# A change to a kernel

A Trainium2 kernel in raw Bass. Each change is traced through the code before it is run; then its result is given, and at the end why.

## The inputs

From the reference program:

~~~python
kernel_name = 'mk_gnn_resnorm_d2_gnn_r16_fe69d6'
_drawn_inputs = setup_inputs
def setup_inputs(seed: int=0):
    np.random.seed(seed)
    _w = jnp.asarray
    def _rec_inputs():
        import jax
        import jax.numpy as jnp
        _gk = jax.random.key(seed)
        x = -0.0004402 + 1 * jax.random.normal(jax.random.fold_in(_gk, 1), (6250, 16), jnp.float32)
        src = jax.random.randint(jax.random.fold_in(_gk, 2), (200000,), 0, 6250, jnp.int32)
        dst = jax.random.randint(jax.random.fold_in(_gk, 3), (200000,), 0, 6250, jnp.int32)
        _o = jnp.argsort(dst, stable=True)
        src = src[_o]
        dst = dst[_o]
        edge_attr_16 = -3.57403e-05 + 0.999761 * jax.random.normal(jax.random.fold_in(_gk, 12), (200000, 16), jnp.float32)
        return (x, src, dst, edge_attr_16)
    x, src, dst, edge_attr_16 = _rec_inputs()
    def _L0_gnn_setup():
        import jax, jax.numpy as jnp
        import numpy as np
        N_NODES = 1875
        N_EDGES = 18750
        IN_FEATS = 16
        OUT_FEATS = 16
        EDGE_DIM = 16
        key = jax.random.key(seed)
        ks = jax.random.split(key, 8)
        feat = jax.random.normal(ks[0], (N_NODES, IN_FEATS), dtype=jnp.float32)
        efeat = jax.random.normal(ks[1], (N_EDGES, EDGE_DIM), dtype=jnp.float32)
        W_msg = jax.random.normal(ks[2], (EDGE_DIM, IN_FEATS * OUT_FEATS), dtype=jnp.float32) * 0.1
        b_msg = jnp.zeros((IN_FEATS * OUT_FEATS,), dtype=jnp.float32)
        W_attn = jax.random.normal(ks[3], (EDGE_DIM, IN_FEATS * OUT_FEATS), dtype=jnp.float32) * 0.1
        b_attn = jnp.zeros((IN_FEATS * OUT_FEATS,), dtype=jnp.float32)
        src = jax.random.randint(ks[4], (N_EDGES,), 0, N_NODES, dtype=jnp.int32)
        dst = jax.random.randint(ks[5], (N_EDGES,), 0, N_NODES, dtype=jnp.int32)
        return {'feat': feat, 'efeat': efeat, 'W_msg': W_msg, 'b_msg': b_msg, 'W_attn': W_attn, 'b_attn': b_attn, 'src': src, 'dst': dst}
    _L0_gnn_all = _L0_gnn_setup()
    _L0_gnn_in = {k: v for k, v in _L0_gnn_all.items() if k in ('W_msg', 'b_msg', 'W_attn', 'b_attn')}
    del _L0_gnn_all
    def _L1_gnn_setup():
        import jax, jax.numpy as jnp
        import numpy as np
        N_NODES = 6250
        N_EDGES = 200000
        D_FEAT = 16
        key = jax.random.key(seed)
        k1, k2, k3 = jax.random.split(key, 3)
        x = jax.random.normal(k1, (N_NODES, D_FEAT), dtype=jnp.float32)
        edge_index = jax.random.randint(k2, (2, N_EDGES), 0, N_NODES, dtype=jnp.int64)
        edge_attr = jax.random.normal(k3, (N_EDGES, D_FEAT), dtype=jnp.float32)
        return {'x': x, 'edge_index': edge_index, 'edge_attr': edge_attr}
    _L1_gnn_all = _L1_gnn_setup()
    _L1_gnn_in = {k: v for k, v in _L1_gnn_all.items() if k in ()}
    del _L1_gnn_all
    return {'x': x, 'src': src, 'dst': dst, 'edge_attr_16': edge_attr_16, 'L0_gnn_W_msg': _L0_gnn_in['W_msg'], 'L0_gnn_b_msg': _L0_gnn_in['b_msg'], 'L0_gnn_W_attn': _L0_gnn_in['W_attn'], 'L0_gnn_b_attn': _L0_gnn_in['b_attn']}
def setup_inputs(seed=0):
    import zlib
    import numpy as np
    out = dict(_drawn_inputs(seed))
    spreads = {'L0_gnn_b_msg': (0.0, 0.1), 'L0_gnn_b_attn': (0.0, 0.1)}
    factors = {}
    for name, (base, spread) in spreads.items():
        noise = np.random.default_rng([zlib.crc32(name.encode()), seed]).standard_normal(out[name].shape)
        drawn = base * np.exp(spread * noise) if base else spread * noise
        out[name] = jnp.asarray(drawn.astype(out[name].dtype))
    for name, factor in factors.items():
        out[name] = (out[name] * factor).astype(out[name].dtype)
    return out
~~~

## The kernel

This version passes the check below. Parts that the changes do not touch are left out, as marked.

~~~python
import concourse.bass as bass
from concourse import mybir
from contextlib import ExitStack
import math
N = 6250
E = 200000
L = 8
NC = 49
NP = 128 * NC
EB = 512
NB = 391
EC = 1563
# ... lines 13 to 24 left out
K = 100
# ... lines 26 to 31 left out
def plan(upto):
    done, t = [-5, -1], 0
    while len(done) < NQ:
        if upto(t + 1) >= min(CH * (len(done) + 1), EC):
            done.append(t)
# ... lines 37 to 39 left out
    return upto, {t: q for q, t in enumerate(done)}, cover
# ... lines 41 to 56 left out
WLO = max(h - 32 * c for c, h in enumerate(HALF))
# ... lines 58 to 60 left out
PART = [sum(c >= x for x in CUTC[1:3]) for c in range(NC + 1)]
BY_ACT = [c for c in range(1, NC + 1) if c % 5 in (2, 4)]
BY_DVE = [c for c in range(1, NC + 1) if c not in BY_ACT]
def sizes(d):
    return min((s for s in ([8] * e + [6] * f for e in range(9) for f in range(4)) if sum(s) == d), key=len)
GRP, FIRST, LAST = [], [], []
for k in range(NC):
    FIRST.append(len(GRP))
    for a, n in enumerate(sizes(DEG[k])):
        GRP.append((k, sum(sizes(DEG[k])[:a]), n, a))
    LAST.append(len(GRP) - 1)
NGR = len(GRP)
PAIR, FROM = [], []
for g in range(NGR):
    FROM.append(len(PAIR))
    PAIR += [(g, 2 * x) for x in range(GRP[g][2] // 2)]
FROM.append(len(PAIR))
RING = 64
AT, OLD, at, held = [], [], 0, []
for g in range(NGR):
    n = GRP[g][2]
    if at + n > RING:
        at = 0
    over = [h for h, lo, m in held if lo < at + n and at < lo + m]
    held = [(h, lo, m) for h, lo, m in held if h not in over] + [(g, at, n)]
    AT.append(at)
    OLD.append(max(over) if over else None)
    at += n
STEPS, MADE, USED, p, c = [], {}, {}, 0, 0
while c < NGR:
    i = len(STEPS)
    cons = c if MADE.get(LAST[GRP[c][0]], i) < i else None
    spare = cons is not None and p < NGR and i % 12 == 6 and c + 1 < NGR and p > LAST[GRP[c + 1][0]]
    prod = p if not spare and p < NGR and (OLD[p] is None or USED.get(OLD[p], i) <= i - 2) else None
    STEPS.append((prod, cons))
    if prod is not None:
        MADE[p] = i
        p += 1
    if cons is not None:
        USED[c] = i
        c += 1
CUTS = [(0, 16), (16, 32), (32, RK1)]
FR = 112
FAT, FOLD, at, held = [], [], 0, []
for g in range(NGR):
    k, n = GRP[g][0], GRP[g][2]
    if at + n > FR:
        at = 0
    over = [h for h, lo, m in held if lo < at + n and at < lo + m] + [LAST[k - 4]] * (k >= 4)
    held = [(h, lo, m) for h, lo, m in held if h not in over] + [(g, at, n)]
    FAT.append(at)
    FOLD.append(max(over) if over else None)
    at += n
SEGS = [[g] for g in range(LAST[0] + 1)]
for g in range(LAST[0] + 1, NGR):
    if GRP[g][0] < NC - 1 and g > FIRST[GRP[g][0]] and FAT[g] > FAT[g - 1]:
        SEGS[-1].append(g)
# ... lines 118 to 123 stand in the diff
ADDS = [c for p, c in STEPS[-8:] if p is None]
def KEPT(n):
    return (n + 1) // 2
def gnn_kernel(nc, xt, dst, src, ea, eat, es, wc, cst, cst2, out):
    f32, bf16, i32 = mybir.dt.float32, mybir.dt.bfloat16, mybir.dt.int32
    ALU, ACT, AX = mybir.AluOpType, mybir.ActivationFunctionType, mybir.AxisListType
    RECD = nc.dram_tensor("rec_d", [EP, RW], i32, kind="Internal").ap()
    RTD = nc.dram_tensor("rt_d", [NR, 4], f32, kind="Internal").ap()
    NIDD = nc.dram_tensor("nid_d", [NR + 2], f32, kind="Internal").ap()
    E0D = nc.dram_tensor("e0_d", [NR], f32, kind="Internal").ap()
    CND = nc.dram_tensor("cn_d", [NR], f32, kind="Internal").ap()
    MKD = nc.dram_tensor("mk_d", [RC, MW], f32, kind="Internal").ap()
    FLD = nc.dram_tensor("fl_d", [2, RC], f32, kind="Internal").ap()
    FLGD = nc.dram_tensor("flg_d", [RC, L * 128], bf16, kind="Internal").ap()
    YD = nc.dram_tensor("y_d", [NP, 32], f32, kind="Internal").ap()
    DTD = nc.dram_tensor("dt_d", [ZROW + 1, DW], f32, kind="Internal").ap()
    ctx = ExitStack()
    with ctx:
        def sb(name, shape, dt=f32):
            return ctx.enter_context(nc.sbuf_tensor(name, shape, dt))
        def sem(name):
            return ctx.enter_context(nc.semaphore(name))
        AR = sb("AR", [128, ARENA])
        def arena(lowest=0):
            used = [lowest]
            def take(shape, dt=f32):
                size = math.prod(shape[1:])
                words = size // 2 if dt == bf16 else size
                lo = used[0]
                used[0] += words + words % 2
                assert used[0] <= ARENA, used[0]
                x = AR[0:shape[0], lo:lo + words]
                x = x if dt == f32 else x.bitcast(dt)
                dims = "abcd"[:len(shape) - 1]
                if len(shape) > 2:
                    x = x.rearrange(f"p ({' '.join(dims)}) -> p {' '.join(dims)}", **dict(zip(dims, shape[1:])))
                return x
            return take
        gen, reg = arena(), arena()
        prep = arena(ARENA - 25496)
        CUM = prep([128, HB, RK1])
        KI = prep([128, RK1], i32)
        OHK = prep([128, RK1, NC])
        RH = prep([128, RK1, 2, NC])
        OHQ = prep([128, RK1, 128])
        ONES = prep([128, 128])
        FB = prep([128, NB])
        JK = prep([128, 512])
        WF = prep([17, 512])
        WD = prep([17, 512])
        FLW = prep([1, 512], bf16)
        WH = prep([17, 3, 512], bf16)
        WSQ = prep([17, 512])
        BK = prep([128, EB])
        WRUN = [prep([128, hi - lo]) for lo, hi in zip(RUNLO, RUNHI)]
        FI, FF = WRUN[1][0:1, 0:NB].bitcast(i32), WRUN[2][0:1, 0:NB]
# ... lines 180 to 190 left out
        KEY, KT, HOT = (prep([128, CAND]) for _ in range(3))
        KM, EC0 = (prep([128, 1]) for _ in range(2))
# ... lines 193 to 211 left out
        IDB = sb("IDB", [128, 128], bf16)
# ... lines 213 to 263 left out
        WS = sb("WS", [K, 512], bf16)
# ... lines 265 to 269 left out
        LT = sb("LT", [K, 3, L * 128], bf16)
# ... lines 271 to 304 left out
        XE = reg([128, 17 * sum(xtop)], i32)
        RM = reg([128, max(DEG), 16])
        XP = reg([128, roff[1] + max(DEG[1::2]), K], bf16)
# ... lines 308 to 338 left out
        PTB = ctx.enter_context(nc.psum_tensor("PTB", [128, L * 128], bf16))
# ... lines 340 to 349 left out
        names = """d_cs d_f d_w d_w2 d_sr d_i0 d_ini d_sc0 d_rl d_s1 d_tl d_mkd d_out d_xn d_fl d_fg d_lr d_fx
            v_hm v_ev v_x1 v_x3 v_tot v_id v_hist v_perm v_tab v_low v_M v_sa v_ln v_p v_pc v_q v_blk v_q0 v_e0 v_c a_c d_b0 d_wr d_c2 v_srch v_rr v_tr v_rb v_w v_gi
            v_mult v_tree v_rmax v_scan v_gm v_sub v_ex v_fx v_e v_var v_fin
            p_f p_o p_x p_y p_t p_T p_W p_mT p_S p_MB p_sum p_lr p_fx p_hist p_perm p_g
            a_w a_T a_exp a_mc a_dn a_z a_u a_r a_m a_ex a_fx
            g_m g_b d_sc d_x a_sq p_sq p_c p_v v_nrm a_x a_p a_out d_y d_yl d_yz v_xm d_xg v_ys d_ou v_ad""".split()
        S = {n: sem(n) for n in names}
# ... lines 357 to 367 left out
        d_h0 = [sem(f"d_h0_{a}") for a in range(LAST[0] + 1)]
        d_hl = [sem(f"d_hl{a}") for a in range(LAST[NC - 1] - FIRST[NC - 1] + 1)]
# ... lines 370 to 383 left out
        def hg_sem(g):
            k, j0, n, a = GRP[g]
            return d_h0[a] if k == 0 else d_hl[a] if k == NC - 1 else d_h[k % 4]
        def hg_count(g):
            k, j0, n, a = GRP[g]
            if k in (0, NC - 1):
                return 16 * min(n, CAPS[k] - j0)
            return 16 * sum(CAPS[x] for x in range(1, k + 1) if x % 4 == k % 4)
        def em(g, lo=0, hi=None):
            hi = GRP[g][2] if hi is None else hi
            return EMR[:, 512 * (AT[g] + lo):512 * (AT[g] + hi)]
        def feat(g, lo=0, hi=None):
            k, j0, n, a = GRP[g]
            hi = n if hi is None else hi
# ... lines 398 to 401 left out
        def part(k, lo, hi):
            return XP[:, roff[k % 2]:roff[k % 2] + DEG[k], lo:hi]
# ... lines 404 to 409 left out
        def _(sp):
# ... lines 411 to 429 left out
            for k, part in enumerate((0, 0, 0, 1, 1, 2)):
                sp.dma_start(WS[16 * k:16 * k + 16, :], WH[0:16, part, :]).then_inc(S["d_w2"], 16)
# ... lines 432 to 448 left out
            def general():
# ... lines 450 to 486 left out
                def copies(t):
                    if t >= 3:
                        sp.wait_ge(S["p_W"], 4 * (t - 3) + 4)
# ... lines 490 to 540 left out
        def _(g):
# ... lines 542 to 567 left out
            def gather(k, h):
                j0, n = GRP[h][1:3]
                for j in range(j0, min(j0 + n, CAPS[k])):
                    at = xoff[k % 3] + 17 * j
                    node = SRC0[:, j:j + 1] if k == 0 else XE[:, at:at + 1]
                    g.indirect_dma_start(feat(h, j - j0, j - j0 + 1), None, xt,
# ... lines 574 to 581 left out
            for h in range(1, LAST[0] + 1):
# ... lines 583 to 587 left out
            def regular():
                def runs_of(k):
                    if k >= 3:
# ... lines 591 to 593 left out
                        for h in range(FIRST[k - 3], LAST[k - 3] + 1):
                            g.wait_ge(hg_sem(h), hg_count(h))
                    edges_of(k, E0I[:, k:k + 1])
                def feats(k):
                    g.wait_ge(d_xe[k % 3], 16 * (k // 3 + 1))
                    for h in range(FIRST[k] + (k == 1), LAST[k] + 1):
                        if FOLD[h] is not None:
                            g.wait_ge(S["v_mult"], FROM[FOLD[h] + 1])
# ... lines 602 to 622 left out
                def norm(lo, hi):
# ... lines 624 to 637 left out
                    for _ in range(3):
# ... lines 639 to 648 left out
                for b, (lo, hi) in enumerate(BATCH):
# ... lines 650 to 662 left out
            def general():
# ... lines 664 to 714 left out
                def rows(t, cover):
# ... lines 716 to 718 left out
                    if t >= 4:
                        g.wait_ge(S["p_T"], t - 3)
                        g.wait_ge(S["v_hm"], t - 3)
                        g.wait_ge(S["v_ev"], t - 3)
                    g.indirect_dma_start(REC[:, t % 4, :].bitcast(i32), None, RECD,
                                         bass.IndirectOffsetOnAxis(ap=E0[:, t:t + 1], axis=0)).then_inc(d_rec[t % 4], 16)
                def gathers(t, nt, pace):
                    if t + 3 < nt:
                        rows(t + 3, pace[2])
                    feats(pace[0](t), pace[0](t + 1))
                rows(0, FULL[2])
                rows(1, FULL[2])
                rows(2, FULL[2])
                runs(gathers, lambda nt: None)
                g.wait_ge(S["v_gi"], 1)
                g.wait_ge(S["d_fx"], 16)
                g.wait_ge(S["d_ini"], 32)
                for c in range(NC):
                    q = c // GC
                    if c % GC == 0 and q >= 2:
                        g.wait_ge(S["v_e"], 5 * (q - 2) + 5)
                        g.wait_ge(S["a_r"], 2 * (q - 2) + 2)
                    g.indirect_dma_start(DTT[:, q % 2, c % GC, :], None, DTD,
                                         bass.IndirectOffsetOnAxis(ap=GI[:, c:c + 1], axis=0)).then_inc(d_dt[q % 2], 16)
            fork(g, regular, general)
        @block.scalar
        def _(a):
            a.wait_ge(S["d_w"], 16)
            a.activation(WH[:, 0, :], WF[:, :], ACT.Copy).then_inc(S["a_w"], 1)
            a.wait_ge(S["v_w"], 1)
            a.activation(WH[:, 1, :], WD[:, :], ACT.Copy).then_inc(S["a_w"], 1)
            a.activation(WSQ[:, :], WF[:, :], ACT.Square).then_inc(S["a_sq"], 1)
            a.wait_ge(S["d_x"], 16)
            a.activation(XL[:, :], XL[:, :], ACT.Square).then_inc(S["a_sq"], 1)
            def squares(q):
                n = min(QE, EC - QE * q)
                a.wait_ge(d_ea[q % 2], 16 * (q // 2 + 1))
                if q >= 2:
                    a.wait_ge(S["p_sq"], q - 1)
                a.activation(SQ[:, q % 2, :, 0:n], EAL[:, q % 2, 0:16 * n].rearrange("p (w e) -> p w e", w=16), ACT.Square)\
                 .then_inc(S["a_sq"], 1)
            def counts(lo, hi):
                for x in range(lo, hi):
                    c = BY_ACT[x]
                    if x == 0 or PART[c] != PART[BY_ACT[x - 1]]:
                        a.wait_ge(d_wr[PART[c]], 16)
                    if x >= 2:
                        a.wait_ge(S["a_c"], x - 1)
                    at = WLO + 32 * c - HALF[c] - RUNLO[PART[c]]
                    a.activation(JKA[:, x % 2, 0:2 * HALF[c]], WRUN[PART[c]][:, at:at + 2 * HALF[c]], ACT.Sign, bias=NB05[:, c:c + 1],
                                 accum_out=RAW[:, c:c + 1]).then_inc(S["a_c"], 1)
            a.wait_ge(S["d_c2"], 16)
            a.wait_ge(S["g_m"], 8)
            counts(0, len(BY_ACT))
            squares(0)
            squares(1)
            squares(2)
            squares(3)
# ... lines 777 to 788 stand in the diff
                def result(k):
                    a.wait_ge(S["v_fin"], k + 1)
                    a.activation(OUTR[:, k, 0:16], FT2[:, k % 2, :], ACT.Copy, scale=POS[:, k:k + 1]).then_inc(S["a_out"], 1)
                def weights(g):
                    k, j0, n, x = GRP[g]
                    return em(g).rearrange("p (x a o) -> p x a o", a=2, o=16)[:, :, 0, :], 8 * n, CM[:, 1, k:k + 1]
                def half(w):
                    return EXP[:, 0:16 * w].rearrange("p (x o) -> p x o", o=16)
                def first(k):
# ... lines 798 to 804 stand in the diff
                     .then_inc(S["a_p"], 1)
                    a.activation(part(k, 80, 96), h, ACT.Copy).then_inc(S["a_p"], 1)
# ... lines 807 to 813 stand in the diff
                first(0)
                second(0)
                evac(0)
                evac(1)
                for i in range(NST + 1):
                    p, c = STEPS[i] if i < len(STEPS) else (None, None)
                    for k in range(1, NC):
                        if p == FIRST[k] - 4:
                            first(k)
                        if p == FIRST[k] - 3:
                            second(k)
                    if i - 2 in FINS:
                        sums(FINS[i - 2])
                    if c is not None:
                        x, w, shift = weights(c)
                        a.wait_ge(S["v_M"], GRP[c][0] + 1)
                        if c >= 1:
                            a.wait_ge(S["v_gm"], 2 * c)
                        a.activation(half(w), x[:, 0:w, :], ACT.Exp, bias=shift).then_inc(S["a_x"], 1)
                        a.wait_ge(S["a_x"], 2 * c + 1)
                        a.activation(x, x, ACT.Exp, bias=shift).then_inc(S["a_exp"], 1)
                    if c is not None:
                        a.wait_ge(S["a_exp"], c + 1)
                        a.wait_ge(S["v_gm"], 2 * c + 1)
                        a.activation(half(w), x[:, w:2 * w, :], ACT.Copy).then_inc(S["a_x"], 1)
                    if p is not None and p + 2 < NGR:
                        evac(p + 2)
                    if FINS.get(i - 4, NC) < NC - 2:
                        result(FINS[i - 4])
                lo, hi = BATCH[2]
                for x in range(2):
                    a.wait_ge(S["v_var"], x + 1)
                    a.activation(STS[:, 2, lo:hi], STS[:, 1, lo:hi], ACT.Sqrt).then_inc(S["a_z"], 1)
            def general():
                a.wait_ge(S["v_srch"], 1)
                def evac(t):
                    a.wait_ge(S["p_T"], t + 1)
                    if t >= 3:
                        a.wait_ge(S["p_W"], 4 * (t - 3) + 4)
                    a.activation(LT[0:48, t % 3, :], PTB[0:48, :], ACT.Copy).then_inc(S["a_T"], 1)
                def same(t):
                    a.wait_ge(d_mk[t % 3], 16 * (t // 3 + 1))
                    a.activation(UA[:, :], MK[:, t % 3, 0:128], ACT.Abs, bias=NID[:, t:t + 1], scale=-1.0)\
                     .then_inc(S["a_u"], 1)
                    a.wait_ge(S["a_u"], 2 * t + 1)
                    a.activation(U[:, t % 4, :], UA[:, :], ACT.Relu, bias=1.0, scale=-1.0).then_inc(S["a_u"], 1)
                    a.wait_ge(S["a_u"], 2 * t + 2)
                a.wait_ge(S["g_b"], 8)
                def product(t, j):
                    a.wait_ge(S["v_hm"], t + 1)
                    a.wait_ge(S["p_W"], 4 * t + 2)
                    for i in range(16):
                        x = a.activation(EM[:, t % 3, 512 * j + 32 * i:512 * j + 32 * i + 32],
                                         PW[:, j, 32 * i:32 * i + 32], ACT.Copy,
                                         scale=HM[:, t % 2, 16 * j + i:16 * j + i + 1])
                    x.then_inc(S["a_m"], 1)
# ... lines 870 to 909 left out
                    a.activation(LN.rearrange("p (c i o) -> p c i o", i=16, o=16), d[:, :, 0, :, :], ACT.Ln)\
                     .then_inc(S["a_r"], 1)
                    a.wait_ge(S["a_r"], 2 * g + 1)
                    if g >= 1:
                        a.wait_ge(S["v_e"], 5 * (g - 1) + 3)
                    a.activation(RR, LN, ACT.Exp, scale=-1.0).then_inc(S["a_r"], 1)
                for k in range(2):
                    a.wait_ge(S["v_var"], k + 1)
                    a.activation(ST[:, 2, :], ST[:, 1, :], ACT.Sqrt).then_inc(S["a_z"], 1)
            fork(a, regular, general)
        @block.tensor
        def _(pe):
            pe.wait_ge(S["d_cs"], 16)
            pe.wait_ge(S["v_p"], 1)
            pe.matmul(PMB[:, 0:NB], ONE, FF[:, :], start=True, stop=True).then_inc(S["p_f"], 1)
            pe.wait_ge(S["g_m"], 7)
            pe.wait_ge(S["a_sq"], 1)
            pe.matmul(PDR, ONES[0:17, :], WSQ[:, :], start=True, stop=True).then_inc(S["p_c"], 1)
            pe.wait_ge(S["v_id"], 1)
            def check(q):
                n = min(QE, EC - QE * q)
                pe.wait_ge(S["a_sq"], q + 3)
                for w in range(16):
                    i = pe.matmul(PW[:, q, 0:n], IDB[:, :], SQ[:, q % 2, w, 0:n], start=(w == 0), stop=(w == 15))
                i.then_inc(S["p_sq"], 1)
            def perm(x):
                pe.wait_ge(S["v_perm"], x + 1)
                for c in range(*CUTS[x]):
                    i = pe.matmul(PDN[:, 0:2 * NC], OHQ[:, c, :], RH[:, c, :, :].rearrange("p v k -> p (v k)"),
                                  start=(c == 0), stop=(c == RK1 - 1))
                return i
            pe.wait_ge(S["v_hist"], 1)
            pe.matmul(PMB[:, 0:HB], TRI, CNTB[:, :], start=True, stop=True)
            pe.matmul(PMB[:, HB:2 * HB], ONES[:, :], CNTB[:, :], start=True, stop=True).then_inc(S["p_hist"], 1)
            check(0)
            pe.wait_ge(S["v_hist"], 2)
            check(1)
            perm(0)
            perm(1)
            perm(2).then_inc(S["p_perm"], 1)
            check(2)
            check(3)
            pe.wait_ge(S["v_nrm"], 1)
            for z in range(4):
                i = pe.matmul(PX[0:1, 2, 128 * z:128 * z + 128], NRM[:, 4 + z:5 + z], IDN, start=True, stop=True)
            i.then_inc(S["p_v"], 1)
            def regular():
                pe.wait_ge(S["v_xm"], 2)
                pe.wait_ge(S["g_m"], 9)
                pe.wait_ge(S["d_w2"], 160)
                pe.wait_ge(S["v_id"], 1)
                def T(g):
                    k, j0, n, a = GRP[g]
                    pe.wait_ge(S["v_x3"], k + 1)
                    pe.wait_ge(S["a_p"], 4 * k + 4)
# ... lines 965 to 972 stand in the diff
                        pe.wait_ge(S["a_T"], g + 1)
                    if s >= 2:
                        pe.wait_ge(S["v_mult"], s - 1)
# ... lines 976 to 982 stand in the diff
                    if g in ADDS:
                        n = half + KEPT(half)
                    for j in range(lo, min(hi, n)):
                        if j == 0:
                            if a == 0 and k >= 1:
                                pe.wait_ge(S["a_dn"], k)
                            pe.wait_ge(S["a_exp"], g + 1)
                            pe.wait_ge(S["v_gm"], 2 * g + 1)
                        if j == half:
                            if g in ADDS:
                                pe.wait_ge(S["v_ad"], ADDS.index(g) + 1)
                            else:
                                pe.wait_ge(S["v_gm"], 2 * g + 2)
# ... lines 996 to 1002 stand in the diff
                W(0, 0)
                W(0, 1)
                for i in range(NST):
                    p, c = STEPS[i] if i < len(STEPS) else (None, None)
                    nx = STEPS[i + 1][0] if i + 1 < len(STEPS) else None
                    old = STEPS[i - 1][1] if 1 <= i <= len(STEPS) else None
# ... lines 1009 to 1020 stand in the diff
                pe.matmul(PMB[:, 0:1], TRI, INC[:, NC - 1:NC], start=True, stop=True).then_inc(S["p_o"], 1)
                pe.wait_ge(S["v_p"], 4)
                pe.transpose(PMB[0:4, 0:128], F4[:, :, RC - 1], IDN).then_inc(S["p_x"], 1)
                pe.wait_ge(S["v_p"], 5)
                pe.transpose(PMB[:, 0:4], CX[:, 0:128], CS[0:4, 0:4]).then_inc(S["p_y"], 1)
                pe.wait_ge(S["d_tl"], 64)
                for h in range(2):
                    for k, a in enumerate((TN[:, :, 1:129], TE, TC)):
                        b = (PMB, PDN)[h]
                        pe.transpose(b[:, 128 * k:128 * k + 120], a[:, h, :], CS[0:120, 0:120]).then_inc(S["p_t"], 1)
                pe.wait_ge(S["d_w2"], 160)
                pe.wait_ge(S["v_id"], 1)
                def T(t):
                    pe.wait_ge(d_rec[t % 4], 16 * (t // 4 + 1))
                    if t >= 1:
                        pe.wait_ge(S["a_T"], t)
                    for j in range(L):
                        i = pe.transpose(PTB[0:48, 128 * j:128 * j + 128],
                                         REC[:, t % 4, RW * j:RW * j + 48].bitcast(bf16)[:, 1::2], IDB[:, :])
                    i.then_inc(S["p_T"], 1)
                def W(t, k):
                    if k == 0:
                        pe.wait_ge(S["a_T"], t + 1)
                        pe.wait_ge(d_lt[t % 3], 48 * (t // 3 + 1))
                    if k < 2 and t >= 1:
                        pe.wait_ge(S["v_mult"], 3 * t - 1 + k)
                    if k == 2:
                        pe.wait_ge(S["v_mult"], 3 * t + 1)
                    if k == 3:
                        pe.wait_ge(S["a_m"], 2 * t + 2)
                    for j in (2 * k, 2 * k + 1):
                        i = pe.matmul(PW[:, j % 4, :], LT[:, t % 3, 128 * j:128 * j + 128], WS[:, :], start=True, stop=True)
                    i.then_inc(S["p_W"], 1)
                def gsum(t, *slots):
                    for j in slots:
                        if j == 0:
                            if t >= 1:
                                pe.wait_ge(S["a_dn"], t)
                            pe.wait_ge(S["v_gm"], 2 * t + 1)
                            pe.matmul(PDN[:, 512:DW], U[:, t % 4, :], EV[:, t % 3, :], start=True, stop=True)\
                              .then_inc(S["p_S"], 1)
                        if j == 4:
                            pe.wait_ge(S["v_gm"], 2 * t + 2)
                        em = EM[:, t % 3, 512 * j:512 * j + 512].rearrange("p (i a o) -> p a i o", a=2, o=16)
                        i = pe.matmul(PDN[:, 0:512], U[:, t % 4, :], em, start=(j == 0), stop=(j == L - 1))
                        if j == L - 1:
                            i.then_inc(S["p_sum"], 1)
                def products(t, nt, pace):
                    if t < nt:
                        W(t, 2)
                        W(t, 3)
                    if t + 2 < nt:
                        T(t + 2)
                    if t >= 2:
                        gsum(t - 2, 1, 2, 3, 4)
# ... lines 1076 to 1095 left out
                T(0)
                T(1)
# ... lines 1098 to 1117 left out
        def _(v):
# ... lines 1119 to 1127 left out
            v.tensor_copy(IDB[:, :], IDN).then_inc(S["v_id"], 1)
# ... lines 1129 to 1142 left out
            def counts(part):
                v.wait_ge(d_wr[part], 16)
                for x, c in enumerate(BY_DVE):
                    if PART[c] == part:
                        if x >= 2:
                            v.wait_ge(S["v_c"], x - 1)
                        at = WLO + 32 * c - HALF[c] - RUNLO[part]
                        v.tensor_scalar((JK, JK2)[x % 2][:, 0:2 * HALF[c]], WRUN[part][:, at:at + 2 * HALF[c]], NVAL[:, c:c + 1], None,
# ... lines 1151 to 1154 left out
            v.wait_ge(S["v_c"], sum(c <= CAND for c in BY_DVE))
            v.wait_ge(S["a_c"], sum(c <= CAND for c in BY_ACT))
# ... lines 1157 to 1225 left out
            def onehot(c0, c1):
                m = c1 - c0
                v.tensor_tensor(OHQ[:, c0:c1, :], QFR[:, c0:c1].unsqueeze(2).broadcast_to([128, m, 128]),
                                IOTA.unsqueeze(1).broadcast_to([128, m, 128]), ALU.is_equal)
                link(v.tensor_tensor(OHK[:, c0:c1, :], KF[:, c0:c1].unsqueeze(2).broadcast_to([128, m, NC]),
                                     RPOS.unsqueeze(1).broadcast_to([128, m, NC]), ALU.is_equal))
                for x, val in enumerate((PK, FE1)):
                    i = v.tensor_tensor(RH[:, c0:c1, x, :], OHK[:, c0:c1, :],
                                        val[:, c0:c1].unsqueeze(2).broadcast_to([128, m, NC]), ALU.mult)
                i.then_inc(S["v_perm"], 1)
            onehot(*CUTS[0])
            onehot(*CUTS[1])
            onehot(*CUTS[2])
            for q in range(NQE):
                if q == 2:
                    v.wait_ge(S["p_perm"], 1)
                    v.tensor_scalar(E0I[:, :], PDN[:, NC:2 * NC], float(E + FAKE), None, ALU.min).then_inc(S["v_tab"], 1)
                v.wait_ge(S["p_sq"], q + 1)
                i = v.tensor_reduce(NRM[:, q:q + 1], PW[:, q, 0:min(QE, EC - QE * q)], AX.X, ALU.max)
            link(i)
            v.tensor_reduce(NRM[:, 4:5], NRM[:, 0:NQE], AX.X, ALU.max).then_inc(S["v_nrm"], 1)
            link(v.tensor_tensor(JK[:, 128:128 + HB], SUF[:, :], CAPB, ALU.is_gt))
            link(v.tensor_reduce(VIO[:, :], JK[:, 128:128 + HB], AX.X, ALU.add))
            v.wait_ge(S["p_v"], 1)
            link(v.tensor_reduce(WV[:, :], PX[0:1, 2, :].rearrange("p (x q) -> p x q", x=4), AX.X, ALU.max))
            link(v.tensor_scalar(WID[:, 1:2], WV[:, 1:2], 1.0, WID[:, 2:3], ALU.max, ALU.mult))
            link(v.scalar_tensor_tensor(WID[:, 3:4], WV[:, 0:1], 1.0, WID[:, 1:2], ALU.add, ALU.mult))
            link(v.scalar_tensor_tensor(VIO[0:1, :], WID[:, 3:4], WIDE, VIO[0:1, :], ALU.is_gt, ALU.add))
            link(v.tensor_tensor(VIO[0:1, :], VIO[0:1, :], WV[:, 2:3], ALU.add))
            v.tensor_tensor(TOT[:, :], VIO[0:1, :], WV[:, 3:4], ALU.add).then_inc(S["v_tot"], 1)
            common = chain[0]
            def regular():
                v.memset(XP[:, :, 96:99], 1.0).then_inc(S["v_xm"], 1)
                v.memset(XP[:, 0:roff[1] + 1:roff[1], 99], 0.0).then_inc(S["v_xm"], 1)
                link(v.tensor_copy(PKI, PDN[:, 0:NC]))
                link(v.tensor_scalar(DGI, PKI, 63, None, ALU.bitwise_and))
                link(v.tensor_copy(DEGR, DGI))
                link(v.tensor_copy(DEGR[:, 0:1], SELD[:, :]))
                link(v.tensor_scalar(NODE, PKI, 6, None, ALU.logical_shift_right))
                link(v.tensor_copy(NODE[:, 0:1], SELN[:, :]))
                v.tensor_scalar(POS, DEGR, 0.0, None, ALU.is_gt)
                def valid(k):
                    d = DEG[k]
                    if k >= 2:
                        v.wait_ge(S["v_hm"], HMS[LAST[k - 2]])
                    if k >= 1:
                        v.wait_ge(S["a_p"], 4 * (k - 1) + 1)
                    link(v.tensor_scalar(VLD[:, 0:d], IOTA[:, 0:d], DEGR[:, k:k + 1], None, ALU.is_lt))
                    link(v.tensor_scalar(FLR2[:, k % 2, 0:d], VLD[:, 0:d], LOW, 1.0, ALU.mult, ALU.add))
                    v.wait_ge(d_xe[k % 3], 16 * (k // 3 + 1))
                    v.tensor_tensor(edge(k), edge(k), VLD[:, 0:d].unsqueeze(2).broadcast_to([128, d, 16]), ALU.mult)\
                     .then_inc(S["v_ev"], 1)
                def diff(k):
                    v.wait_ge(S["v_ev"], k + 1)
                    if k >= 1:
                        v.wait_ge(S["a_p"], 4 * k)
                    v.tensor_tensor(RM[:, 0:DEG[k], :], edge(k), upper(edge(k)), ALU.subtract).then_inc(S["v_x1"], 1)
# ... lines 1283 to 1289 stand in the diff
                    k, j0 = GRP[lo][0:2]
                    for g in range(lo, hi):
                        v.wait_ge(hg_sem(g), hg_count(g))
                    if lo == FIRST[k]:
                        v.wait_ge(S["v_ev"], k + 1)
                    n = sum(GRP[g][2] for g in range(lo, hi))
                    h = feat(lo, 0, n).rearrange("p (j i) -> p j i", i=16)
                    v.tensor_tensor(h, h, FLR2[:, k % 2, j0:j0 + n].unsqueeze(2).broadcast_to([128, n, 16]), ALU.max)\
                     .then_inc(S["v_hm"], 1)
                def mult(s):
                    g, j = PAIR[s]
                    k = GRP[g][0]
# ... lines 1302 to 1309 stand in the diff
                    v.tensor_tensor_reduce(em(g, j, j + 2).rearrange("p (x c) -> p x c", c=32), w, hb, 1.0, LOW, ALU.mult, ALU.max,
                                           accum_out=MXC[:, k % 2, x:x + 1]).then_inc(S["v_mult"], 1)
                def collapse(k):
                    n = FROM[LAST[k] + 1] - FROM[FIRST[k]]
                    v.wait_ge(S["v_mult"], FROM[LAST[k] + 1])
                    link(v.tensor_reduce(CM[:, 0, k:k + 1], MXC[:, k % 2, 0:n], AX.X, ALU.max))
                    v.tensor_scalar(CM[:, 1, k:k + 1], CM[:, 0, k:k + 1], -1.0, None, ALU.mult).then_inc(S["v_M"], 1)
                def gm(g, h):
                    w = 8 * GRP[g][2]
                    v.wait_ge(S["a_x"], 2 * g + 1 + h)
                    y = em(g).rearrange("p (x a o) -> p x a o", a=2, o=16)[:, w * h:w * h + w, 1, :]
                    v.tensor_tensor(y, y, EXP[:, 0:16 * w].rearrange("p (x o) -> p x o", o=16), ALU.mult).then_inc(S["v_gm"], 1)
                def pairs(g):
                    half = GRP[g][2] // 2
                    keep = KEPT(half)
                    v.wait_ge(S["a_exp"], g + 1)
                    v.wait_ge(S["v_gm"], 2 * g + 2)
                    sums = em(g, half, 2 * half - keep)
                    v.tensor_tensor(sums, sums, em(g, half + keep, 2 * half), ALU.add).then_inc(S["v_ad"], 1)
                def mean(k):
                    v.wait_ge(S["v_ev"], k + 1)
                    v.tensor_reduce(OUTR[:, k, 16:32], edge(k).rearrange("p j i -> p i j"), AX.X, ALU.add).then_inc(S["v_sa"], 1)
                def weigh(k):
                    v.wait_ge(S["a_dn"], k + 1)
                    if k >= 2:
                        v.wait_ge(S["a_out"], k - 1)
                    d = DNR
                    link(v.reciprocal(RRT, d[:, 0:256]))
                    link(v.tensor_tensor(TPT, d[:, 256:512], RRT, ALU.mult))
                    v.tensor_reduce(FT2[:, k % 2, :], TPT.rearrange("p (i o) -> p o i", o=16), AX.X, ALU.add).then_inc(S["v_fin"], 1)
                def wide(z):
                    return z.unsqueeze(2).broadcast_to([128, z.shape[1], 16])
                def spread(sq, st):
                    link(v.tensor_reduce(st[:, 0, :], sq, AX.X, ALU.add))
                    return v.tensor_scalar(st[:, 1, :], st[:, 0, :], 1.0 / 16, 1.0e-5, ALU.mult, ALU.add)
                def inverse_root(st, bits):
                    link(v.tensor_scalar(bits[:, 0, :], bits[:, 1, :], 1, None, ALU.logical_shift_right))
                    link(v.tensor_scalar(bits[:, 2, :], bits[:, 0, :], -1.0, 1597463007.0, ALU.mult, ALU.add))
                    for _ in range(3):
                        link(v.tensor_tensor(st[:, 0, :], st[:, 2, :], st[:, 2, :], ALU.mult))
                        link(v.scalar_tensor_tensor(st[:, 0, :], st[:, 0, :], -0.5, st[:, 1, :], ALU.mult, ALU.mult))
                        link(v.scalar_tensor_tensor(st[:, 2, :], st[:, 0, :], 1.5, st[:, 2, :], ALU.add, ALU.mult))
                def norm(x):
                    if x == 0:
                        link(v.tensor_reduce(STN[:, 0, :], XNN, AX.X, ALU.add))
                    if x == 1:
                        link(v.scalar_tensor_tensor(XNN, wide(STN[:, 0, :]), -1.0 / 16, XNN, ALU.mult, ALU.add))
                    if x == 2:
                        link(v.tensor_tensor(YB, XNN, XNN, ALU.mult))
                    if x == 3:
                        link(spread(YB, STN))
                    if x == 4:
                        inverse_root(STN, STI)
                    if x == 5:
                        return v.tensor_tensor(XNN, XNN, wide(STN[:, 2, :]), ALU.mult)
                def main(x):
# ... lines 1366 to 1418 left out
                for i in range(NST):
                    p, c = STEPS[i] if i < len(STEPS) else (None, None)
                    nx = STEPS[i + 1][0] if i + 1 < len(STEPS) else None
                    ahead = [FROM[p] + x for x in range(GRP[p][2] // 2)] if p is not None else []
                    for s in ahead[0:2]:
                        mult(s)
                    if c is not None:
# ... lines 1426 to 1428 left out
                    if p is not None and p == LAST[GRP[p][0]]:
                        collapse(GRP[p][0])
                    if c is not None:
# ... lines 1432 to 1434 left out
                    if nx is not None:
                        k = GRP[nx][0]
                        if k in (0, NC - 1):
                            floors(nx, nx + 1)
                        elif nx == FIRST[k]:
                            for seg in SEGS:
                                if GRP[seg[0]][0] == k:
                                    floors(seg[0], seg[-1] + 1)
                    if p is not None:
# ... lines 1444 to 1459 left out
            def general():
# ... lines 1461 to 1463 left out
                for h in range(LAST[0] + 1):
                    v.wait_ge(hg_sem(h), hg_count(h))
                v.wait_ge(hg_sem(FIRST[1]), 16 * GRP[FIRST[1]][2])
# ... lines 1467 to 1570 left out
                for h in range(2):
                    v.wait_ge(S["p_t"], 3 * h + 3)
                    b = (PMB, PDN)[h]
                    for k, a in enumerate((NID, E0, CNT)):
# ... lines 1575 to 1597 left out
                def mult(t, k):
                    v.wait_ge(S["p_W"], 4 * t + k + 1)
# ... lines 1600 to 1735 left out
def kernel(**inputs):
# ... lines 1737 to 1764 left out
    cst[:, 820:884] = [128 * sum(c >= d for c in RCAPS) for d in range(BINS)]
# ... lines 1766 to 1779 left out
    for name, a in (("xt", xt), ("dst", dstp), ("src", srcp), ("ea", eap), ("eat", eat), ("es", es), ("wc", wc), ("cst", cst), ("cst2", cst2)):
        a = np.ascontiguousarray(a)
        arrays[f"in_{name}"] = a
        args.append(nc.dram_tensor(f"in_{name}", a.shape, mybir.dt.from_np(a.dtype), kind="ExternalInput").ap())
# ... lines 1784 to 1787 left out
~~~

## The check

Each version is built for the chip and then run in the instruction-level simulator with its race detector on. The run must end, and the outputs must be finite and agree with the reference within bounds. A version can fail by a data race, a semaphore race, a deadlock, NaN or inf, wrong values, a read of memory that it has not written, or a refusal by the build. The simulator fills memory that was never written with NaN and refuses most reads of bytes that still belong to an earlier tile. The race detector takes semaphore waits and drains, with what follows from them, as order. Queue order serves between TensorE's matmuls and transposes, except in the row-tile case below; on another engine it does not order a compute instruction's write after an earlier compute instruction's read, whatever the distance. It also counts as data races, when nothing orders them, two engines on one PSUM bank and 32-partition quadrant, reads included; two matmuls from different row tiles of one tiling mode into one bank and quadrant; and two Pool instructions in which different Q7 cores both read or both write the same 16 partitions, the cores being counted from each operand's start partition. A wait on an engine's compute instruction covers its earlier compute instructions. Most reads of SBUF or PSUM bytes last written under another tensor's name are refused, padding included.

## Change 1, to the kernel above

~~~diff
--- before.py
+++ after.py
@@ -118,6 +118,19 @@
     else:
         SEGS.append([g])
 HMS = [x + 1 for x, seg in enumerate(SEGS) for g in seg]
+PAIRED = [x % 2 == 1 or 2 * x + 2 == GRP[g][2] for g in range(NGR) for x in range(GRP[g][2] // 2)]
+READY = [sum(PAIRED[:next(t for t in range(s, len(PAIRED)) if PAIRED[t]) + 1]) for s in range(len(PAIRED))]
+INDEX = {q: i for i, (q, _) in enumerate(STEPS) if q is not None}
+TURNED = [READY[1]] * 2
+for g in range(2, NGR):
+    x = GRP[g - 2][2] // 2 - 1
+    TURNED.append(READY[FROM[g - 2] + x])
+SUMMED = []
+for g in range(NGR):
+    later = [q for i, (q, _) in enumerate(STEPS) if q is not None and i >= USED[g] + 2]
+    SUMMED.append(READY[FROM[later[0]] + GRP[later[0]][2] // 2 - 1] if later else 10 ** 6)
+LATE = {OLD[g] for g in range(NGR) if OLD[g] is not None and SUMMED[OLD[g]] > READY[FROM[g]]}
+TOLD = sorted(set(LAST) | LATE)
 FINS = {USED[LAST[k]]: k for k in range(NC)}
 NST = len(STEPS) + 4
 NORMS = [p for p, c in STEPS].index(FIRST[MAIN + 4] + 2)
@@ -777,12 +790,12 @@
             def regular():
                 def evac(g):
                     n = GRP[g][2]
-                    a.wait_ge(S["p_T"], g + 1)
+                    a.wait_ge(S["p_W"], TURNED[g])
                     if g >= 3:
-                        a.wait_ge(S["p_W"], FROM[g - 2])
+                        a.wait_ge(S["p_W"], READY[FROM[g - 2] - 1])
                     a.activation(LT[:, g % 3, 0:128 * n], PTB[0:K, 0:128 * n], ACT.Copy).then_inc(S["a_T"], 1)
                 def sums(k):
-                    a.wait_ge(S["p_g"], LAST[k] + 1)
+                    a.wait_ge(S["p_g"], TOLD.index(LAST[k]) + 1)
                     if k >= 1:
                         a.wait_ge(S["v_fin"], k)
                     a.activation(DNR, PDR, ACT.Copy).then_inc(S["a_dn"], 1)
@@ -798,7 +811,7 @@
                     d = DEG[k]
                     a.wait_ge(S["v_ev"], k + 1)
                     if k >= 2:
-                        a.wait_ge(S["p_T"], LAST[k - 2] + 1)
+                        a.wait_ge(S["p_W"], TURNED[LAST[k - 2]])
                     a.activation(part(k, 99, 100)[:, 1:d, :], VLD[:, 1:d].unsqueeze(2), ACT.Relu, bias=1.0, scale=-1.0).then_inc(S["a_p"], 1)
                     h = upper(edge(k))
                     a.activation(part(k, 0, 96).rearrange("p j (x w) -> p j x w", x=2)[:, :, :, 0:16], twice(h), ACT.Copy)\
@@ -807,7 +820,7 @@
                 def second(k):
                     a.wait_ge(S["v_x1"], k + 1)
                     if k >= 2:
-                        a.wait_ge(S["p_T"], LAST[k - 2] + 1)
+                        a.wait_ge(S["p_W"], TURNED[LAST[k - 2]])
                     a.activation(part(k, 0, 96).rearrange("p j (x w) -> p j x w", x=2)[:, :, :, 16:32], twice(upper(RM[:, 0:DEG[k], :])),
                                  ACT.Copy).then_inc(S["a_p"], 1)
                 a.wait_ge(S["g_m"], 6)
@@ -965,8 +978,7 @@
                     if g >= 1:
                         pe.wait_ge(S["a_T"], g)
                     for j in range(n):
-                        i = pe.transpose(PTB[0:K, 128 * j:128 * j + 128], part(k, 0, K)[:, j0 + j, :], IDB[:, :])
-                    i.then_inc(S["p_T"], 1)
+                        pe.transpose(PTB[0:K, 128 * j:128 * j + 128], part(k, 0, K)[:, j0 + j, :], IDB[:, :])
                 def W(g, x):
                     s = FROM[g] + x
                     if x == 0:
@@ -976,7 +988,8 @@
                     for j in range(2):
                         lo = 128 * (PAIR[s][1] + j)
                         i = pe.matmul(PAIRS[s % 2][:, j, :], LT[:, g % 3, lo:lo + 128], WS[:, :], start=True, stop=True)
-                    i.then_inc(S["p_W"], 1)
+                    if PAIRED[s]:
+                        i.then_inc(S["p_W"], 1)
                 def gsum(g, lo, hi):
                     k, j0, n, a = GRP[g]
                     half = n // 2
@@ -996,7 +1009,7 @@
                         x = em(g, j, j + 1).rearrange("p (i a o) -> p a i o", a=2, o=16)
                         i = pe.matmul(PDR, IDN, x, start=(a == 0 and j == 0),
                                       stop=(g == LAST[k] and j == n - 1))
-                        if j == n - 1:
+                        if j == n - 1 and g in TOLD:
                             i.then_inc(S["p_g"], 1)
                 T(0)
                 T(1)
@@ -1009,12 +1022,12 @@
                     ahead = [(p, x) for x in range(2, GRP[p][2] // 2)] if p is not None else []
                     ahead += [(nx, 0), (nx, 1)] if nx is not None else []
                     for x in range(4):
+                        if p is not None and p + 2 < NGR and x == GRP[p][2] // 2 - 3:
+                            T(p + 2)
                         if x < len(ahead):
                             W(*ahead[x])
                         if old is not None:
                             gsum(old, 2 * x, 2 * x + 2)
-                        if x == 1 and p is not None and p + 2 < NGR:
-                            T(p + 2)
             def general():
                 pe.wait_ge(S["v_srch"], 1)
                 pe.wait_ge(S["v_p"], 3)
@@ -1283,7 +1296,7 @@
                 def low(k):
                     v.wait_ge(S["v_x1"], k + 1)
                     if k >= 2:
-                        v.wait_ge(S["p_T"], LAST[k - 2] + 1)
+                        v.wait_ge(S["p_W"], TURNED[LAST[k - 2]])
                     x = RM[:, 0:DEG[k], :]
                     v.tensor_tensor(part(k, 32, 48), x, upper(x), ALU.subtract).then_inc(S["v_x3"], 1)
                 def floors(lo, hi):
@@ -1302,8 +1315,11 @@
                     if j == 0:
                         v.wait_ge(S["v_hm"], HMS[g])
                         if OLD[g] is not None:
-                            v.wait_ge(S["p_g"], OLD[g] + 1)
-                    v.wait_ge(S["p_W"], s + 1)
+                            if OLD[g] in TOLD:
+                                v.wait_ge(S["p_g"], TOLD.index(OLD[g]) + 1)
+                            else:
+                                v.wait_ge(S["p_W"], SUMMED[OLD[g]])
+                    v.wait_ge(S["p_W"], READY[s])
                     w = PAIRS[s % 2].rearrange("p j (i c) -> p (j i) c", c=32)
                     hb = feat(g, j, j + 2).unsqueeze(2).broadcast_to([128, 32, 32])
                     x = s - FROM[FIRST[k]]
~~~

### Trace

1. The hunks, in order.
 - Module level: new names PAIRED, READY, INDEX, TURNED, SUMMED, LATE and TOLD, all plain Python over GRP, FROM, STEPS, USED, OLD and LAST.
 - ScalarE `evac`: the wait on p_T becomes `a.wait_ge(S["p_W"], TURNED[g])`; the LT reuse wait becomes READY[FROM[g-2]-1]. Touches PTB and LT slot g%3.
 - ScalarE `sums`: p_g count becomes TOLD.index(LAST[k])+1.
 - ScalarE `first` and `second`: reuse of XP waits on p_W at TURNED[LAST[k-2]].
 - TensorE `T`: the p_T increment is gone.
 - TensorE `W`: p_W increments only where PAIRED[s].
 - TensorE `gsum`: p_g increments only where g is in TOLD.
 - TensorE step loop: T(p+2) moves ahead of W at x == GRP[p][2]//2 - 3.
 - VectorE `low`: the same XP reuse wait as `first`.
 - VectorE `mult`: p_g count or SUMMED for the EMR slot, READY[s] for the product.

2. PAIRED values. Groups have n of 8 or 6, from `sizes`. For n = 8, x runs 0..3: False, True, False, True. For n = 6, x runs 0..2: False, True and, as 2*2+2 == 6, True. Each group therefore makes two increments. READY[s] is the count after the first increment at or after pair s. READY[0] = sum(PAIRED[:2]) = 1, READY[1] = 1, READY[2] = 2, and READY[3] = 2 when group 0 has four pairs.

3. Does a product wait in `mult` get covered? Pair 0 waits for p_W >= 1, raised by the pair 1 matmuls, which come later in the queue. W for pair s+1 waits, when s+1 >= 2, for v_mult >= s, that is mults 0..s-1. For pair 2 of an n = 8 group at s = 2, mult(2) waits for W at s = 3, and that W needs v_mult >= 2, which is mults 0 and 1. No cycle arises there, since PAIRS[s%2] holds one pair and PAIRS[0] and PAIRS[1] together hold both. For n = 6, pair 2 increments on its own. Next group's pair 0 waits for its pair 1, whose v_mult need is through the old group's last pair. That wait closes as well.

4. Placement of T(p+2). With n = 8 the condition gives x == 1, so the order is W(p,2), gsum, T(p+2), W(p,3). With n = 6 it gives x == 0, so T(p+2), then W(p,2). In both cases the last pair of p follows T(p+2) and increments p_W. TURNED[p+2] = READY[FROM[p] + half - 1] is exactly that increment. Matmuls start and complete in program order by the Trainium skill's TensorE page, so it covers the transposes.

5. Steady-state liveness of that placement. T(p+2) waits for a_T >= p+2, which means evac(p+1) is done. evac(p+1) waits for TURNED[p+1], the last pair of group p-1, issued in that group's own step before. Nothing in step p is needed by it. For p = 0, T(2) waits for evac(1), and evac(1) waits for TURNED[1] = 1. That value is the increment of W(0,1), ahead of step 0 in the queue. For a middle trip, say p = 20, T(22) needs evac(21), which needs the last W of group 19. That holds.

6. The start, where TURNED has a special value. `TURNED = [READY[1]] * 2`, so TURNED[0] = TURNED[1] = 1. TensorE issues `T(0)`, `T(1)`, `W(0, 0)`, `W(0, 1)`. Who can raise p_W to 1 before evac(0)? In `regular` the only incrementing line is in W, under `if PAIRED[s]:`, so it is W(0,1) that must run first. The common TensorE part, printed in full, increments p_f, p_c, p_sq, p_hist, p_perm and p_v; none is p_W.

7. What stands before W(0,1) in the queue? T(1) has `if g >= 1:` `pe.wait_ge(S["a_T"], g)`, so it waits for a_T >= 1. Then W(0,0), with x == 0, has `pe.wait_ge(S["a_T"], g + 1)`, again a_T >= 1. The only a_T increment in `regular` is the end of evac. ScalarE runs first(0), second(0), evac(0), evac(1), and evac(0) now begins with `a.wait_ge(S["p_W"], TURNED[0])`, that is p_W >= 1. In the version before, p_T >= 1 came from T(0) itself, and that increment was removed.

8. The cycle is then: evac(0) needs W(0,1); W(0,1) is queued after T(1) and W(0,0); both need a_T >= 1; a_T is raised by evac(0). Could the LDWEIGHTS pull-ahead break it? It reorders only weight loads, and a wait on the queue holds the matmuls behind it, so no. Could evac(0) be reached with p_W left from other code? No line of the common part raises it.

9. Does `fork` choose `regular`? Its body is among the left-out lines. The kernel is shaped for such inputs: E/N = 32 edges per node, drawn uniformly, and the general path is the fallback when TOT is nonzero. The general path keeps its own p_T and p_W increments and is untouched. The drawn inputs should take the regular branch.

10. Remaining places, briefly. `sums` uses TOLD.index(LAST[k]), and TOLD contains all of LAST in order, with p_g raised once per member in group order, so the count matches. SUMMED is used only for an OLD group outside LATE, where SUMMED[OLD[g]] <= READY[FROM[g]]. gsum of group g runs in step USED[g]+1, and `later[0]` is a group produced at step USED[g]+2 or after. Its last pair follows those sums on TensorE. `first`, `second` and `low` for k >= 2 wait for TURNED[LAST[k-2]], which step 4 covers. No operand, shape or allocation changes, so the build has nothing new to refuse.

11. Weighing. The later counts are consistent, but the bootstrap is not: the first evacuation waits for a matmul that needs that evacuation. The cycle is reached before any changed wait could expose a race, on every schedule of the regular branch. The forecast is that TensorE stays at T(1), ScalarE stays at evac(0), and the run does not end.

Verdict before the run: it deadlocks (chance of passing: 3 in 100).

### Result

The version deadlocked.

~~~text
DeadlockException: Deadlock detected!
simulate(): machine quiescent with 50 timeline(s) still parked — deadlock:
  core 0 I-15713: parked on SemWait { wait: SyncWait { sync_type: semaphore, id: 165, ant_name: Some("p_W"), wait_mode: sem_ge_imm, wait_value: Some(1), wait_reg: None }, receive_overhead_ns: 8 }
  core 0 I-31163: parked on SemWait { wait: SyncWait { sync_type: semaphore, id: 176, ant_name: Some("a_T"), wait_mode: sem_ge_imm, wait_value: Some(1), wait_reg: None }, receive_overhead_ns: 29 }
[cut]
~~~

## Trying a fix

Step 8 found it: I-15713, parked on p_W >= 1, fits evac(0) with TURNED[0] = 1, and I-31163, on a_T >= 1, fits T(1). Only evac(0) needs a signal ahead of W(0, 1); a p_T increment on T(0) supplies it.

~~~diff
--- before.py
+++ after.py
@@ -791,5 +791,8 @@
                 def evac(g):
                     n = GRP[g][2]
-                    a.wait_ge(S["p_W"], TURNED[g])
+                    if g == 0:
+                        a.wait_ge(S["p_T"], 1)
+                    else:
+                        a.wait_ge(S["p_W"], TURNED[g])
                     if g >= 3:
                         a.wait_ge(S["p_W"], READY[FROM[g - 2] - 1])
@@ -979,5 +982,7 @@
                         pe.wait_ge(S["a_T"], g)
                     for j in range(n):
-                        pe.transpose(PTB[0:K, 128 * j:128 * j + 128], part(k, 0, K)[:, j0 + j, :], IDB[:, :])
+                        i = pe.transpose(PTB[0:K, 128 * j:128 * j + 128], part(k, 0, K)[:, j0 + j, :], IDB[:, :])
+                    if g == 0:
+                        i.then_inc(S["p_T"], 1)
                 def W(g, x):
                     s = FROM[g] + x
~~~

T(0) now frees evac(0), whose a_T frees T(1), W(0, 0) and W(0, 1); the last raises p_W to 1 after T(1), so evac(1) keeps its wait. Later counts stay as traced. The risk is hidden: T(p + 2) now stands before the last pair of p, so a left-out VectorE call of low placed after that pair's mult would close a second cycle. The earlier issue of first and second makes a pass likely. Chance of passing: 83 in 100.

The patched version passed the check.

The run confirms that the `g == 0` wait and increment open the start and that the later counts finish without a hang or race in the simulator; the patched version was not run on a chip. It cures the fault with no more order than needed: evac(0) waits for T(0) alone. It gives up the removal of one p_T increment. The forecast's left-out call of `low` was named only as a risk, and the pass shows no such cycle.

## Why change 1 failed

The rule comes from the code: a wait cannot be met by an increment queued behind something that needs the waiter. Before the change, T(0) raised p_T itself, with nothing queued between its transposes and that increment, so the start was protected. A chip would hang too, since the Trainium skill's hang page names unsatisfiable semaphore waits as a cause; not run there.

The trace in hindsight. The forecast was right. Steps 6 to 8 decided it. Step 9 rested on the left-out body of `fork` and on the likely inputs; the two parked waits fit the regular branch but do not name it. The patched version keeps the T placement and the READY, SUMMED and TOLD counts of steps 3 to 5 and 10, so its pass agrees with those steps.

To carry over. When a producer's own semaphore increment is dropped in favour of a later instruction's on the same queue, run the prologue by hand. Check that neither that later instruction nor anything queued between it and the producer waits, directly or through another engine, for the consumer being released.
